# Transformer layer: attention between two half-step feed-forward blocks with block quantisation

A Trainium2 kernel in raw Bass, and a series of changes to it. Each change is traced through the code, then its result is given.

The kernel runs as a chain of phases, each with its own `Block` and semaphores; the residual `m.x`, the transposed weights and the row statistics stay in SBUF between phases. `ffn_phase` pipelines 64 row tiles: GPSIMD and the vector engine quantise, the tensor engine transposes and multiplies, and the scalar engine copies `ps_zT` and `ps_hT` to SBUF. `project_phase` splits queries and keys into three bf16 parts and stores them in DRAM. `attend_phase` loops over 64 heads with three `Q`/`K`/`V` slots and a ring of three PSUM banks, in which score maxima for later heads are computed while the current head is exponentiated. Within a phase the engines are ordered by counting semaphores whose thresholds are computed from the tile or head index.

## The inputs

The reference program's inputs, by name, type and shape:

~~~text
L0_attn_x: float32 [4, 2048, 256]
L0_attn_w_qkv: float32 [768, 256]
L0_attn_w_out: float32 [256, 256]
L0_ffn_w_gate: float32 [704, 256]
L0_ffn_w_up: float32 [704, 256]
L0_ffn_w_down: float32 [256, 704]
~~~

## The kernel

This version passes the check below. Parts that the changes do not touch are left out, as marked.

~~~python
from contextlib import ExitStack
import numpy as np
import concourse.bass as bass
from concourse import mybir
ALU = mybir.AluOpType
ACT = mybir.ActivationFunctionType
AX = mybir.AxisListType
F32 = mybir.dt.float32
BF16 = mybir.dt.bfloat16
I32 = mybir.dt.int32
P = 128
D = 256
I = 704
H = 16
DH = 16
B, S = 4, 2048
KT = S // P
NT = B * KT
KD = D // P
FC = 6
BLK = 16
HW = I // 2
LAST = I - (FC - 1) * P
EPS = 1e-5
EXPONENT = 0x7F800000
ROUNDER = 1.5 * 2.0**22
SHRINK = 1.0 + 2.0**-22
TINY = 1e-12
def blocks_of(ap):
    return ap.rearrange("p (b k) -> p b k", k=BLK)
def spread(scale, width):
    return scale.unsqueeze(2).broadcast_to([P, width // BLK, BLK])
def staged(eng, step, n, back, ahead, unroll=2):
    lo = -(-(back + 2) // unroll) * unroll
    hi = lo + (n - ahead - lo) // unroll * unroll
# ... lines 36 to 40 left out
    for i in range(hi, n + back):
        step(i, i % unroll, lambda k, i=i: 0 <= i + k < n)
def batches(eng, body):
    body(0)
    with eng.Fori(1, B) as b:
        body(b)
PAIRS = 6 * DH
ROWS = PAIRS + 3
LOADS = 6
def load_head(sp, m, Q, K, n, loaded):
    for s, dst, order in ((0, Q, ((0, 3, True), (1, 2, True), (2, 1, True))),
                          (1, K, ((0, 3, False), (0, 2, False), (0, 1, False)))):
        row = 0
        src = m.qk_parts[s].rearrange("a (g d) t -> a g d t", d=DH)
        for part, times, same in order:
            if same:
                ap = src[part:part + 1, n].broadcast_to([times, DH, S])
            else:
                ap = src[part:part + times, n]
            sp.dma_start(dst[row:row + times * DH, :], ap).then_inc(loaded, 16)
            row += times * DH
class Memory:
    pass
def weights_phase(nc, m, x, w_qkv, w_out, w_gate, w_up, w_down):
    GU = 2 * I // P
    W1, W2 = GU * D, KD * I
    with ExitStack() as ctx:
        def sb(name, shape, dt=F32):
            return ctx.enter_context(nc.sbuf_tensor(name, shape, dt))
        def sem(name):
            return ctx.enter_context(nc.semaphore(name))
# ... lines 72 to 79 left out
        NB = (W1 + W2) // BLK
        amax, scale, inv = (sb(n, [P, NB]) for n in ("w_amax", "w_scale", "w_inv"))
        ps = ctx.enter_context(nc.psum_tensor("w_ps", [P, 8, 512], F32))
# ... lines 83 to 88 left out
        ROUNDERS = 8
        gu_quantised, dn_step = sem("gate_up_quantised"), sem("w_down_step")
        DN_STEPS = 3
# ... lines 92 to 109 left out
        with nc.Block() as block:
            @block.sync
            def _(sp):
                sp.dma_start(gu3[:, 0:full, :], w_gate[0:full * P, :].rearrange("(r p) d -> p r d", p=P)).then_inc(gate_loaded, 16)
                sp.dma_start(gu3[0:half, full, :], w_gate[full * P:I, :]).then_inc(ffn_loaded, 16)
                sp.dma_start(gu3[half:P, full, :], w_up[0:half, :]).then_inc(ffn_loaded, 16)
                sp.dma_start(gu3[:, full + 1:GU, :], w_up[half:I, :].rearrange("(r p) d -> p r d", p=P)).then_inc(ffn_loaded, 16)
                sp.dma_start(dn3, w_down.rearrange("(r p) i -> p r i", p=P)).then_inc(ffn_loaded, 16)
                sp.dma_start(qkv_raw[:], w_qkv.rearrange("(r p) d -> p r d", p=P)).then_inc(proj_loaded, 16)
                sp.dma_start(out_raw[:], w_out.rearrange("(r p) d -> p r d", p=P)).then_inc(proj_loaded, 16)
                for b in range(B):
                    sp.dma_start(m.x[:, b * KT:(b + 1) * KT, :], x[b].rearrange("(p k) d -> p k d", k=KT)).then_inc(x_loaded[b], 16)
            @block.gpsimd
            def _(pool):
                nc.gpsimd.memset(m.ident[:], 0.0).then_inc(ident_zero, 1)
                nc.gpsimd.memset(m.ident_bf[:], 0.0).then_inc(ident_zero, 1)
                pool.wait_ge(ident_zero, 2)
                for t in (m.ident, m.ident_bf):
                    nc.gpsimd.affine_select(out=t[:], in_=t[:], compare_op=ALU.not_equal, fill=1.0, base=0,
                                            pattern=[[-1, P]], channel_multiplier=1).then_inc(ident_ready, 1)
                s_dn, r_dn = scaled[:, W1:], rounder[:, W1:]
                pool.wait_ge(dve_step, ROUNDERS)
                nc.gpsimd.tensor_tensor(s_dn, s_dn, r_dn, ALU.add).then_inc(dn_step, 1)
                pool.wait_ge(dn_step, 1)
                nc.gpsimd.tensor_tensor(s_dn, s_dn, r_dn, ALU.subtract).then_inc(dn_step, 1)
                pool.wait_ge(dn_step, 2)
                nc.gpsimd.tensor_tensor(blocks_of(dn), blocks_of(s_dn), spread(scale[:, W1 // BLK:], W2), ALU.mult).then_inc(dn_step, 1)
            @block.tensor
            def _(pe):
                pe.wait_ge(ident_ready, 2)
                pe.wait_ge(proj_loaded, 32)
                for j, (pieces, _, rows) in enumerate(jobs):
                    if j == first_quantised:
                        pe.wait_ge(gu_quantised, 1)
                    if j == first_down:
                        pe.wait_ge(dn_step, DN_STEPS)
                    if j >= 8:
                        pe.wait_ge(kept, j - 7)
                    for k, piece in enumerate(pieces):
                        last = nc.tensor.transpose(ps[0:rows, j % 8, k * P:(k + 1) * P], piece, m.ident[:])
                    last.then_inc(turned, 1)
            @block.scalar
            def _(act):
                for j, (pieces, to, rows) in enumerate(jobs):
                    act.wait_ge(turned, j + 1)
                    nc.scalar.copy(to, ps[0:rows, j % 8, 0:len(pieces) * P]).then_inc(kept, 1)
            @block.vector
            def _(dve):
# ... lines 158 to 162 left out
                W = W1 + W2
                W0 = full * D
                nc.vector.memset(m.w_dnT[LAST:P, FC - 1, :], 0.0)
                dve.wait_ge(gate_loaded, 16)
                nc.vector.tensor_reduce(amax[:, 0:W0 // BLK], blocks_of(raw[:, 0:W0]), AX.X, ALU.max, apply_absolute_value=True).then_inc(dve_step, 1)
                n[0] += 1
                dve.wait_ge(ffn_loaded, 64)
# ... lines 170 to 184 left out
def norm_phase(nc, m, tag):
    with ExitStack() as ctx:
        def sb(name):
            return ctx.enter_context(nc.sbuf_tensor(f"{name}_{tag}", [P, NT], F32))
        mean, diff, var, root, corr = (sb(n) for n in ("mean", "diff", "var", "root", "corr"))
        dve_step = ctx.enter_context(nc.semaphore(f"norm_step_{tag}"))
        rooted = ctx.enter_context(nc.semaphore(f"rooted_{tag}"))
        VAR_STEPS = 7
# ... lines 193 to 195 left out
            def _(dve):
                n = [0]
                def link(ins):
                    n[0] += 1
                    ins.then_inc(dve_step, 1)
                    dve.wait_ge(dve_step, n[0])
                link(nc.vector.tensor_tensor(mean[:], mean_e, mean_o, ALU.add))
                link(nc.vector.tensor_scalar(mean[:], mean[:], -0.5, None, ALU.mult))
                link(nc.vector.tensor_tensor(diff[:], mean_e, mean_o, ALU.subtract))
                link(nc.vector.tensor_tensor(diff[:], diff[:], diff[:], ALU.mult))
                link(nc.vector.tensor_tensor(var[:], m2_e, m2_o, ALU.add))
                link(nc.vector.scalar_tensor_tensor(out=var[:], in0=diff[:], scalar=D / 4.0, in1=var[:], op0=ALU.mult, op1=ALU.add))
                link(nc.vector.tensor_scalar(var[:], var[:], 1.0 / D, EPS, ALU.mult, ALU.add))
                dve.wait_ge(rooted, 1)
                link(nc.vector.reciprocal(m.rstd[:], root[:]))
                link(nc.vector.tensor_tensor(corr[:], var[:], m.rstd[:], ALU.mult))
                link(nc.vector.tensor_tensor(corr[:], corr[:], m.rstd[:], ALU.mult))
                link(nc.vector.tensor_scalar(corr[:], corr[:], -0.5, 1.5, ALU.mult, ALU.add))
                link(nc.vector.tensor_tensor(m.rstd[:], m.rstd[:], corr[:], ALU.mult))
                link(nc.vector.tensor_tensor(m.shift[:], mean[:], m.rstd[:], ALU.mult))
            @block.scalar
            def _(act):
                act.wait_ge(dve_step, VAR_STEPS)
                nc.scalar.activation(root[:], var[:], ACT.Sqrt).then_inc(rooted, 1)
def ffn_phase(nc, m, tag, out):
    with ExitStack() as ctx:
        def sb(name, shape, dt=F32):
            return ctx.enter_context(nc.sbuf_tensor(f"{name}_{tag}", shape, dt))
        def sem(name):
            return ctx.enter_context(nc.semaphore(f"{name}_{tag}"))
        def bank(name, shape):
            return ctx.enter_context(nc.psum_tensor(f"{name}_{tag}", shape, F32))
        XB, HB = D // BLK, I // BLK
# ... lines 229 to 251 left out
        AHEAD, LAG = 4, 3
        Z_STEPS = 3
        M_STEPS = 2
        PZ_STEPS = 3
        H_STEPS = 8
        gate = ps_gu[:, 0:2, 0:HW]
        up = ps_gu[:, 2:4, 0:HW]
        def halves(ap):
            return ap.rearrange("p (a i) -> p a i", a=2)
        def straight(step):
            for i in range(-AHEAD, NT + LAG + 1):
                step(i, i % 2, lambda k, i=i: 0 <= i + k < NT)
        with nc.Block() as block:
            @block.scalar
            def _(act):
                def step(i, q, live):
                    if live(1):
                        act.wait_ge(zT_turned, i + 2)
                        if live(-LAG):
                            act.wait_ge(hT_turned, i - LAG + 1)
                        if live(-1):
                            act.wait_ge(gu_done, i)
                        nc.scalar.copy(zT[:, 1 - q, :], ps_zT).then_inc(zT_kept, 1)
                    if live(-LAG):
                        act.wait_ge(hT_turned, i - LAG + 1)
                        if live(-LAG - 2):
                            act.wait_ge(dn_done, i - LAG - 1)
                        nc.scalar.copy(hT[:, 1 - q, :], ps_hT[:, 0:FC * P]).then_inc(hT_kept, 1)
                    if live(4):
                        if live(2):
                            act.wait_ge(z_scaled, i + 3)
                        nc.scalar.activation(z[:, q, :], m.x[:, i + 4, :], ACT.Identity,
# ... lines 284 to 291 left out
            def _(dve):
                def step(i, q, live):
# ... lines 294 to 296 left out
                    if z3:
                        dve.wait_ge(z_ready, i + 4)
                        nc.vector.tensor_reduce(zamax[:], blocks_of(z[:, 1 - q, :]), AX.X, ALU.max, apply_absolute_value=True).then_inc(z_step, 1)
                    if old:
                        dve.wait_ge(dn_done, i - LAG)
                        nc.vector.scalar_tensor_tensor(out=m.x[:, i - LAG - 1, :], in0=ps_dn[:, q, 0:D], scalar=0.5 / SHRINK**2,
                                                       in1=m.x[:, i - LAG - 1, :], op0=ALU.mult, op1=ALU.add).then_inc(x_done, 1)
                    if z3:
                        dve.wait_ge(z_step, (i + 3) * Z_STEPS + 1)
# ... lines 306 to 314 left out
                    if old and out is None:
                        dve.wait_ge(x_done, i - LAG)
                        nc.vector.bn_stats(m.stats[:, i - LAG - 1, :], m.x[:, i - LAG - 1, :])
                    if here:
                        link(1)
                        nc.vector.tensor_reduce(hamax[:], blocks_of(h[:]), AX.X, ALU.max, apply_absolute_value=True).then_inc(h_step, 1)
                    if here:
                        link(2)
# ... lines 323 to 331 left out
                    if z3:
                        dve.wait_ge(z_scaled, i + 4)
                        if live(2):
                            dve.wait_ge(pool_z, (i + 2) * PZ_STEPS + 2)
                        nc.vector.tensor_scalar(zM[:].bitcast(I32), zs[:, 1 - q, :].bitcast(I32), EXPONENT, None, ALU.bitwise_and).then_inc(m_step, 1)
                    if here:
                        link(5)
                        nc.vector.tensor_scalar(hM[:, q, :].bitcast(I32), hs[:, q, :].bitcast(I32), EXPONENT, None, ALU.bitwise_and).then_inc(h_step, 1)
                    if z3:
                        dve.wait_ge(m_step, (i + 3) * M_STEPS + 1)
# ... lines 342 to 350 left out
            def _(pool):
                def step(i, q, live):
                    if live(3):
                        pool.wait_ge(z_step, (i + 4) * Z_STEPS)
                        nc.gpsimd.tensor_tensor(blocks_of(zs[:, 1 - q, :]), blocks_of(z[:, 1 - q, :]), spread(zinv[:, 1 - q, :], D), ALU.mult).then_inc(z_scaled, 1)
                        pool.wait_ge(m_step, (i + 4) * M_STEPS)
                        nc.gpsimd.tensor_tensor(zr[:], zs[:, 1 - q, :], zM[:], ALU.add).then_inc(pool_z, 1)
                        pool.wait_ge(pool_z, (i + 3) * PZ_STEPS + 1)
                        nc.gpsimd.tensor_tensor(zr[:], zr[:], zM[:], ALU.subtract).then_inc(pool_z, 1)
                        pool.wait_ge(pool_z, (i + 3) * PZ_STEPS + 2)
                        if live(1):
                            pool.wait_ge(zT_turned, i + 2)
                        nc.gpsimd.tensor_tensor(blocks_of(zq[:, 1 - q, :]), blocks_of(zr[:]), spread(zscale[:, 1 - q, :], D), ALU.mult).then_inc(pool_z, 1)
                    if live(0):
                        pool.wait_ge(h_step, (i + 1) * H_STEPS)
                        if live(-1):
                            pool.wait_ge(hq_ready, i)
                        nc.gpsimd.tensor_tensor(hr[:], hs[:, q, :], hM[:, q, :], ALU.subtract).then_inc(hr_ready, 1)
                        pool.wait_ge(hr_ready, i + 1)
                        if live(-2):
                            pool.wait_ge(hT_turned, i - 1)
                        nc.gpsimd.tensor_tensor(blocks_of(hq[:, q, 0:I]), blocks_of(hr[:]), spread(hscale[:, q, :], I), ALU.mult).then_inc(hq_ready, 1)
                nc.gpsimd.memset(hq[:, :, I:], 0.0).then_inc(pad_set, 1)
                straight(step)
            @block.tensor
            def _(pe):
                def turn_z(i, q, live):
                    pe.wait_ge(pool_z, (i + 2) * PZ_STEPS)
                    if live(0):
                        pe.wait_ge(zT_kept, i + 1)
                    if live(-LAG - 1):
                        pe.wait_ge(hT_kept, i - LAG)
                    for k in range(KD):
                        last = nc.tensor.transpose(ps_zT[:, k * P:(k + 1) * P], zq[:, 1 - q, k * P:(k + 1) * P], m.ident[:])
                    last.then_inc(zT_turned, 1)
                def step(i, q, live):
                    first = isinstance(i, int) and i == 0
                    if live(1) and not first:
                        turn_z(i, q, live)
                    if live(-LAG):
                        pe.wait_ge(hq_ready, i - LAG + 1)
                        if live(-LAG - 1):
                            pe.wait_ge(hT_kept, i - LAG)
                        for c in range(FC):
                            last = nc.tensor.transpose(ps_hT[:, c * P:(c + 1) * P], hq[:, 1 - q, c * P:(c + 1) * P], m.ident[:])
                        last.then_inc(hT_turned, 1)
                    if live(0):
                        pe.wait_ge(zT_kept, i + 1)
                        if live(-1):
                            pe.wait_ge(h_step, (i - 1) * H_STEPS + 1)
# ... lines 401 to 405 left out
                    if first:
                        turn_z(i, q, live)
                    if live(-LAG):
                        pe.wait_ge(hT_kept, i - LAG + 1)
                        if live(-LAG - 2):
                            pe.wait_ge(x_done, i - LAG - 1)
                        for c in range(FC):
                            last = nc.tensor.matmul(ps_dn[:, 1 - q, 0:D], hT[:, 1 - q, c * P:(c + 1) * P], m.w_dnT[:, c, :],
                                                    start=(c == 0), stop=(c == FC - 1))
                        last.then_inc(dn_done, 1)
                pe.wait_ge(pad_set, 1)
                straight(step)
            if out is not None:
                @block.sync
                def _(sp):
                    G = 4
                    result = out.rearrange("b (p k) d -> b p k d", k=KT)
                    with sp.Fori(0, B) as b:
                        for j in range(KT // G):
                            sp.wait_ge(x_done, b * KT + (j + 1) * G)
                            sp.dma_start(result[b, :, j * G:(j + 1) * G, :],
                                         m.x[:, bass.ds(b * KT + j * G, G), :]).then_inc(stored, 16)
                    sp.wait_ge(stored, 16 * NT // G)
def project_phase(nc, m):
    C = 4
    NC = NT // C
    W = C * P
    MAX_FROM = NC // 2
    DUOS = 2 * KT // (NC - MAX_FROM)
    with ExitStack() as ctx:
        def sb(name, shape, dt=F32):
            return ctx.enter_context(nc.sbuf_tensor(name, shape, dt))
        def sem(name):
            return ctx.enter_context(nc.semaphore(name))
# ... lines 440 to 443 left out
        ps_T = ctx.enter_context(nc.psum_tensor("ps_yT", [P, KD, W], F32))
        ps_qk = ctx.enter_context(nc.psum_tensor("ps_qk", [P, 4, W], F32))
        ps_v = ctx.enter_context(nc.psum_tensor("ps_v", [P, C, D], F32))
# ... lines 447 to 450 left out
        STORES = 6
        duo_full, duo_used = sem("duo_full"), sem("duo_used")
        def chunks(eng, step):
            for i in range(-2, C):
                step(i, i % 2, lambda k, i=i: 0 <= i + k < NC, False)
# ... lines 456 to 461 left out
        with nc.Block() as block:
            @block.scalar
            def _(act):
                def step(i, q, live, maxima):
                    if live(1):
                        act.wait_ge(y_turned, i + 2)
                        if live(-1):
                            act.wait_ge(v_done, i)
                        nc.scalar.copy(yT[:, 1 - q], ps_T[:]).then_inc(yT_kept, 1)
                    if live(-1):
                        act.wait_ge(rested, i)
                        nc.scalar.copy(parts[:, 1 - q, 1], rest[:]).then_inc(middle, 1)
                    if live(2):
                        if live(1):
# ... lines 476 to 481 left out
                    if live(0):
                        act.wait_ge(qk_done, i + 1)
                        if live(-2):
                            act.wait_ge(parts_stored[q], (i // 2) * (16 * STORES) if isinstance(i, int) else (i - q) * (8 * STORES))
                        nc.scalar.copy(parts[:, q, 0], ps_qk[:]).then_inc(high, 1)
                chunks(act, step)
            @block.tensor
# ... lines 489 to 533 left out
            def _(dve):
                v_at = m.va.rearrange("p (b h k d) -> p b k h d", b=B, h=H, d=DH)
                def body(b, maxima):
                    for cc in range(NC // B):
                        if maxima:
                            for r in range(DUOS):
                                duo = (b - B // 2) * (NC // B * DUOS) + cc * DUOS + r
                                dve.wait_ge(duo_full, duo + 1)
                                at = m.mx0.rearrange("p t k -> p (t k)")[:, bass.ds(duo * 2, 2)]
                                nc.vector.tensor_reduce(at, ps_T[:], AX.X, ALU.max).then_inc(duo_used, 1)
                        dve.wait_ge(high, b * (NC // B) + cc + 1)
                        if not isinstance(b, int) or b >= 1 or cc >= 1:
                            dve.wait_ge(low, b * (NC // B) + cc)
                        nc.vector.tensor_tensor(rest[:], ps_qk[:], parts[:, cc % 2, 0], ALU.subtract).then_inc(rested, 1)
                        dve.wait_ge(v_done, b * (NC // B) + cc + 1)
                        for j in range(C):
                            last = nc.vector.tensor_copy(v_at[:, b, cc * C + j], ps_v[:, j].rearrange("p (h d) -> p h d", d=DH))
                        last.then_inc(v_kept, 1)
                for b in range(B // 2):
                    body(b, False)
                with dve.Fori(B // 2, B) as b:
                    body(b, True)
            @block.gpsimd
            def _(pool):
                with pool.Fori(0, NC - 1, 2) as i:
                    for q in range(2):
                        pool.wait_ge(middle, i + q + 1)
                        nc.gpsimd.tensor_tensor(parts[:, q, 2], rest[:], parts[:, q, 1], ALU.subtract).then_inc(low, 1)
            @block.sync
            def _(sp):
                def store(b):
                    for cc in range(NC // B):
                        sp.wait_ge(low, b * (NC // B) + cc + 1)
                        for s in range(2):
                            for part in range(3):
                                rows = m.qk_parts[s, part].rearrange("(b f p) t -> b p f t", b=B, p=P)
                                sp.dma_start(rows[b, :, :, cc * W:(cc + 1) * W],
                                             parts[:, cc % 2, part, 2 * s:2 * s + 2, :]).then_inc(parts_stored[cc % 2], 16)
                store(0)
                for q in range(2):
                    sp.wait_ge(parts_stored[q], 16 * STORES * NC // B // 2)
                load_head(sp, m, m.Q0, m.K0, 0, m.qk_loaded0)
                with sp.Fori(1, B) as b:
                    store(b)
                for q in range(2):
                    sp.wait_ge(parts_stored[q], 16 * STORES * NC // 2)
def attend_phase(nc, m):
    NH = B * H
    SLOTS = 3
    UNITS = 64
    LEAD = 16
    HALF = S // 2
    STRIP = 32
    RING = 3
    FILLS = UNITS + 2
    MAX_AT = 11
    NEG_AT = 13
    OUT_AT = 3
    ORDER = ((True, 0), (False, 0), (True, 1), (False, 1), (False, 2), (True, 2), (False, 3), (True, 3))
    with ExitStack() as ctx:
        def sb(name, shape, dt=F32):
            return ctx.enter_context(nc.sbuf_tensor(name, shape, dt))
        def sem(name):
            return ctx.enter_context(nc.semaphore(name))
        Q = [m.Q0] + [sb(f"Q{s}", [ROWS, S], BF16) for s in range(1, SLOTS)]
        K = [m.K0] + [sb(f"K{s}", [ROWS, S], BF16) for s in range(1, SLOTS)]
        V = [sb(f"V{s}", [P, KT, 32]) for s in range(SLOTS)]
        probs = sb("probs", [P, 4, HALF])
        OT = sb("OT", [P, 512])
        mx = sb("mx", [P, SLOTS, KT, 4])
        neg, neg_rest, zeros = (sb(n, [P, KT]) for n in ("neg_max", "neg_max_rest", "zeros"))
        neg_padded = sb("neg_parts", [P, P], BF16)
        neg_parts = neg_padded[:, 0:3 * KT].rearrange("p (a t) -> p a t", t=KT)
        neg_T = sb("neg_T", [3 * KT, P], BF16)
        denom = sb("inv_sum", [P, 4, 4])
        ps_s = ctx.enter_context(nc.psum_tensor("ps_s", [P, 2, HALF], F32))
        ps_o = ctx.enter_context(nc.psum_tensor("ps_o", [P, 512], F32))
        ps_b = ctx.enter_context(nc.psum_tensor("ps_b", [P, RING, 512], F32))
        qk_loaded = [m.qk_loaded0] + [sem(f"qk_loaded{s}") for s in range(1, SLOTS)]
        v_ready, ones_set = sem("v_ready"), sem("ones_set")
        bank_full, bank_free = sem("bank_full"), sem("bank_free")
        neg_ready, neg_step, neg_loaded = sem("neg_ready"), sem("neg_step"), sem("neg_loaded")
        scored, exped, pv_done = sem("scored"), sem("exped"), sem("pv_done")
        o_kept, inv_done, rows_set = sem("o_kept"), sem("inv_done"), sem("rows_of_ones_set")
        NEG_STEPS, NEG_LOADS = 4, 3
        def heads(eng, body, tail):
            for g in range(NH):
                body(g, g % SLOTS)
            tail()
        FILLS_AHEAD = 1 + LEAD
        def fills_before(g):
            if not isinstance(g, int) or g < NH - 1:
                return g * FILLS + FILLS_AHEAD - (1 if known(g, 1) else 0)
            return (NH - 1) * FILLS + FILLS_AHEAD - 1 - LEAD + (g - (NH - 1))
        def fills_to_neg(n):
            if isinstance(n, int) and n == 0:
# ... lines 630 to 645 left out
        with nc.Block() as block:
            @block.sync
            def _(sp):
                def neg_rows(n, s):
                    sp.wait_ge(bank_free, fills_to_neg(n))
                    for k in range(3):
                        sp.dma_start(Q[s][PAIRS + k:PAIRS + k + 1, :].rearrange("o (t q) -> o t q", q=P),
                                     neg_T[k * KT:(k + 1) * KT, :]).then_inc(neg_loaded, 16)
                def body(g, s):
                    if not isinstance(g, int) or g + 2 < NH:
                        if known(g, 1):
                            sp.wait_ge(scored, g * 2 * KT)
                            load_head(sp, m, Q[(s + 2) % SLOTS], K[(s + 2) % SLOTS], g + 2, qk_loaded[(s + 2) % SLOTS])
                    if not isinstance(g, int) or g + 1 < NH:
                        neg_rows(g + 1, (s + 1) % SLOTS)
                for n in range(1, SLOTS):
                    load_head(sp, m, Q[n], K[n], n, qk_loaded[n])
                neg_rows(0, 0)
                heads(sp, body, lambda: None)
            @block.gpsimd
            def _(pool):
                def keep(n, s):
                    nc.gpsimd.tensor_copy(V[s][:, :, 0:DH], m.va.rearrange("p (g k d) -> p g k d", k=KT, d=DH)[:, n]).then_inc(v_ready, 1)
                def minus_max(n):
# ... lines 670 to 678 left out
                    nc.gpsimd.tensor_tensor(neg_parts[:, 2], neg_rest[:], neg_parts[:, 1], ALU.subtract).then_inc(neg_step, 1)
                def body(g, s):
                    if known(g, 1) and (not isinstance(g, int) or g + 2 < NH):
                        pool.wait_ge(pv_done, g * KT)
                        keep(g + 2, (s + 2) % SLOTS)
                    if not isinstance(g, int) or g + 1 < NH:
                        pool.wait_ge(neg_step, (g + 1) * NEG_STEPS)
                        minus_max(g + 1)
# ... lines 687 to 689 left out
                for s in range(SLOTS):
                    nc.gpsimd.memset(K[s][PAIRS:ROWS, :], 1.0).then_inc(rows_set, 1)
                    pool.wait_ge(rows_set, s + 1)
                    nc.gpsimd.memset(V[s][:, :, DH:DH + 1], 1.0)
# ... lines 694 to 698 left out
            def _(act):
                def keep_o(g):
                    act.wait_ge(pv_done, g * KT)
                    if known(g, 2):
                        act.wait_ge(inv_done, g - 1)
                    nc.scalar.copy(OT[:], ps_o[:]).then_inc(o_kept, 1)
                def body(g, s):
                    for kt in range(KT):
                        for half in range(2):
                            act.wait_ge(scored, g * 2 * KT + 2 * kt + half + 1)
                            if known(g, 1) or kt >= 2:
                                act.wait_ge(pv_done, g * KT + kt - 1)
                            nc.scalar.activation(probs[:, (2 * kt + half) % 4, :], ps_s[:, half, :], ACT.Exp,
                                                 scale=float(DH) ** -0.5).then_inc(exped, 1)
                        if kt == 0 and known(g, 1):
                            keep_o(g)
                heads(act, body, lambda: keep_o(NH))
            @block.vector
            def _(dve):
                def unit(ring, s, k):
                    n, bank = ring.next()
                    dve.wait_ge(bank_full, n + 1)
                    nc.vector.tensor_reduce(mx[:, s, k // 4, bass.ds(k % 4, 1)], ps_b[:, bank, :], AX.X, ALU.max).then_inc(bank_free, 1)
                def minus_max(ring, n, s):
                    dve.wait_ge(bank_free, ring.n)
                    dve.wait_ge(neg_step, n * NEG_STEPS)
                    nc.vector.tensor_reduce(neg[:], mx[:, s], AX.X, ALU.max, negate=True).then_inc(neg_ready, 1)
                def keep_neg(ring, n):
                    at, bank = ring.next()
                    dve.wait_ge(bank_full, at + 1)
                    if known(n, 1):
                        dve.wait_ge(neg_loaded, n * 16 * NEG_LOADS)
                    nc.vector.tensor_copy(neg_T[:], ps_b[0:3 * KT, bank].bitcast(BF16)[:, 0:P]).then_inc(bank_free, 1)
                def normalise(ring, g):
                    at, bank = ring.next()
                    o = ps_b[:, bank].rearrange("p (j c d) -> p j c d", j=4, c=4)
                    dve.wait_ge(bank_full, at + 1)
                    dve.wait_ge(bank_free, at)
                    nc.vector.reciprocal(denom[:], o[:, :, :, DH]).then_inc(inv_done, 1)
# ... lines 738 to 743 left out
                ahead = Ring(0, 0)
                nc.vector.tensor_reduce(neg[:], m.mx0, AX.X, ALU.max, negate=True).then_inc(neg_ready, 1)
                keep_neg(ahead, 0)
                for k in range(LEAD):
                    unit(ahead, 1, k)
                def body(g, s):
                    ring = ring_of(g)
                    more, more2 = (not isinstance(g, int) or g + d < NH for d in (1, 2))
                    for kt in range(KT):
                        for j in range(4):
                            k = LEAD + 4 * kt + j
                            if k < UNITS and more:
                                unit(ring, (s + 1) % SLOTS, k)
                            if k >= UNITS and more2:
                                unit(ring, (s + 2) % SLOTS, k - UNITS)
                        if kt == OUT_AT and known(g, 1):
                            normalise(ring, g)
                        if kt == MAX_AT and more:
                            minus_max(ring, g + 1, (s + 1) % SLOTS)
                        if kt == NEG_AT and more:
                            keep_neg(ring, g + 1)
                heads(dve, body, lambda: normalise(ring_of(NH), NH))
            @block.tensor
            def _(pe):
                def take(ring):
                    n, bank = ring.next()
                    if not isinstance(n, int) or n >= RING:
                        pe.wait_ge(bank_free, n - RING + 1)
                    return bank
                def unit(ring, n, s, k):
                    if k == 0:
                        if not known(n, SLOTS):
                            pe.wait_ge(rows_set, n + 1)
                        pe.wait_ge(qk_loaded[s], 16 * LOADS * (n // SLOTS + 1) if isinstance(n, int) else (n - s) * (16 * LOADS // SLOTS) + 16 * LOADS)
                    qt, kb = k // 4, k % 4
                    bank = take(ring)
                    for j in range(0, P, STRIP):
                        last = nc.tensor.matmul(ps_b[j:j + STRIP, bank, :], Q[s][0:PAIRS, qt * P + j:qt * P + j + STRIP],
                                                K[s][0:PAIRS, kb * 512:(kb + 1) * 512], start=True, stop=True)
                    last.then_inc(bank_full, 1)
                def turn_neg(ring, n):
                    pe.wait_ge(neg_step, (n + 1) * NEG_STEPS)
                    bank = take(ring)
                    nc.tensor.transpose(ps_b[:, bank].bitcast(BF16)[:, 0:P], neg_padded[:], m.ident_bf[:]).then_inc(bank_full, 1)
                def turn_o(ring, g):
                    pe.wait_ge(o_kept, g)
                    bank = take(ring)
                    for j in range(4):
                        last = nc.tensor.transpose(ps_b[:, bank, j * P:(j + 1) * P], OT[:, j * P:(j + 1) * P], m.ident[:])
                    last.then_inc(bank_full, 1)
                def values(g, s, kt):
                    pe.wait_ge(exped, g * 2 * KT + 2 * kt + 2)
                    if kt == 0:
                        pe.wait_ge(v_ready, g + 1)
# ... lines 798 to 804 left out
                def body(g, s):
# ... lines 806 to 808 left out
                    for kt in range(KT):
                        for maxima, c in ORDER:
                            if maxima:
                                k = LEAD + 4 * kt + c
                                if k < UNITS and more:
                                    unit(ring, g + 1, (s + 1) % SLOTS, k)
                                if k >= UNITS and more2:
                                    unit(ring, g + 2, (s + 2) % SLOTS, k - UNITS)
                                continue
                            half = c // 2
                            if c % 2 == 0 and (known(g, 1) or kt >= 1):
                                pe.wait_ge(exped, g * 2 * KT + 2 * kt + half - 1)
                            for j in range(0, P, STRIP):
                                last = nc.tensor.matmul(ps_s[j:j + STRIP, half, (c % 2) * 512:(c % 2 + 1) * 512],
                                                        K[s][:, kt * P + j:kt * P + j + STRIP],
                                                        Q[s][:, c * 512:(c + 1) * 512], start=True, stop=True)
                            if c % 2:
                                last.then_inc(scored, 1)
                        if kt > 0:
                            values(g, s, kt - 1)
                        elif known(g, 1):
                            values(g - 1, (s + 2) % SLOTS, KT - 1)
                        if kt == OUT_AT and known(g, 1):
                            turn_o(ring, g)
                        if kt == NEG_AT and more:
                            turn_neg(ring, g + 1)
                def tail():
                    values(NH - 1, (NH - 1) % SLOTS, KT - 1)
                    turn_o(ring_of(NH), NH)
# ... lines 838 to 843 left out
def merge_phase(nc, m):
    G = 4
    NG = NT // G
    with ExitStack() as ctx:
        def sb(name, shape, dt=F32):
            return ctx.enter_context(nc.sbuf_tensor(name, shape, dt))
        def sem(name):
            return ctx.enter_context(nc.semaphore(name))
        a = sb("a", [P, 2, G, H, DH])
        aT = sb("aT", [P, 2, G * KD, P])
        ps_T = ctx.enter_context(nc.psum_tensor("ps_aT", [P, 2, G * KD, P], F32))
        ps_y = ctx.enter_context(nc.psum_tensor("ps_y", [P, 2, G, D], F32))
        a_ready, a_turned, aT_kept = sem("a_ready"), sem("a_turned"), sem("aT_kept")
        y_done, x_done = sem("y_done"), sem("x2_done")
        with nc.Block() as block:
            @block.gpsimd
            def _(pool):
                heads = m.va.rearrange("p (b h k d) -> p b k h d", b=B, h=H, d=DH)
                def body(b):
                    for j in range(NG // B):
                        i = b * (NG // B) + j
                        if not isinstance(b, int) or j >= 2:
                            pool.wait_ge(a_turned, i - 1)
                        for t in range(G):
                            last = nc.gpsimd.tensor_copy(a[:, j % 2, t], heads[:, b, j * G + t])
                        last.then_inc(a_ready, 1)
                batches(pool, body)
            @block.tensor
            def _(pe):
                def step(i, q, live):
                    if live(1):
                        pe.wait_ge(a_ready, i + 2)
                        if live(-1):
                            pe.wait_ge(aT_kept, i)
                        for t in range(G):
                            flat = a[:, 1 - q, t].rearrange("p h d -> p (h d)")
                            for k in range(KD):
                                last = nc.tensor.transpose(ps_T[:, 1 - q, t * KD + k, :], flat[:, k * P:(k + 1) * P], m.ident[:])
                        last.then_inc(a_turned, 1)
                    if live(0):
                        pe.wait_ge(aT_kept, i + 1)
                        if live(-2):
                            pe.wait_ge(x_done, i - 1)
                        for t in range(G):
                            for k in range(KD):
                                last = nc.tensor.matmul(ps_y[:, q, t, :], aT[:, q, t * KD + k, :], m.w_outT[:, k, :],
                                                        start=(k == 0), stop=(k == KD - 1))
                        last.then_inc(y_done, 1)
                staged(pe, step, NG, 2, 1)
            @block.scalar
            def _(act):
                def step(i, q, live):
                    if live(0):
                        act.wait_ge(a_turned, i + 1)
                        if live(-2):
                            act.wait_ge(y_done, i - 1)
                        nc.scalar.copy(aT[:, q], ps_T[:, q]).then_inc(aT_kept, 1)
                staged(act, step, NG, 2, 0)
            @block.vector
            def _(dve):
                def step(i, q, live):
                    if live(0):
                        dve.wait_ge(y_done, i + 1)
                        tiles = m.x[:, bass.ds(i * G, G), :]
                        nc.vector.tensor_tensor(tiles, ps_y[:, q], tiles, ALU.add).then_inc(x_done, 1)
                        dve.wait_ge(x_done, i + 1)
                        for t in range(G):
                            nc.vector.bn_stats(m.stats[:, i * G + t, :], m.x[:, i * G + t, :])
                staged(dve, step, NG, 2, 0)
def program(nc, x, w_qkv, w_out, w_gate, w_up, w_down, out, qk_parts):
    with ExitStack() as ctx:
        def sb(name, shape, dt=F32):
            return ctx.enter_context(nc.sbuf_tensor(name, shape, dt))
        m = Memory()
        m.x = sb("x_res", [P, NT, D])
        m.va = sb("v_then_heads", [P, NT * D])[:]
        m.w_guT = sb("w_guT", [P, KD, 2 * I])
        m.w_dnT = sb("w_dnT", [P, FC, D])
        m.w_qkvT = sb("w_qkvT", [P, KD, 3 * D])
        m.w_outT = sb("w_outT", [P, KD, D])
        m.ident = sb("ident", [P, P])
        m.ident_bf = sb("ident_bf", [P, P], BF16)
        m.stats = sb("stats", [P, NT, 6])
        m.rstd, m.shift = sb("rstd", [P, NT]), sb("shift", [P, NT])
        m.qk_parts = qk_parts
        m.qk_loaded0 = ctx.enter_context(nc.semaphore("qk_loaded0"))
        weights_phase(nc, m, x, w_qkv, w_out, w_gate, w_up, w_down)
        norm_phase(nc, m, "n1")
        ffn_phase(nc, m, "f1", None)
        norm_phase(nc, m, "n2")
        with ExitStack() as heads_only:
            m.Q0, m.K0 = (heads_only.enter_context(nc.sbuf_tensor(n, [ROWS, S], BF16)) for n in ("Q0", "K0"))
# ... lines 936 to 941 left out
INS = ["L0_attn_x", "L0_attn_w_qkv", "L0_attn_w_out", "L0_ffn_w_gate", "L0_ffn_w_up", "L0_ffn_w_down"]
def kernel(**inputs):
    import concourse.bacc as bacc
    from concourse.bass_utils import run_bass_kernel_spmd
    nc = bacc.Bacc("TRN2", target_bir_lowering=False, num_devices=1)
    arrays, args = {}, []
    for name in INS:
        a = np.ascontiguousarray(inputs[name])
        arrays[f"in_{name}"] = a
        args.append(nc.dram_tensor(f"in_{name}", a.shape, mybir.dt.from_np(a.dtype), kind="ExternalInput").ap())
    out = nc.dram_tensor("out", (B, S, D), F32, kind="ExternalOutput").ap()
    qk_parts = nc.dram_tensor("qk_parts_dram", (2, 3, B * H * DH, S), BF16, kind="Internal").ap()
    program(nc, *args, out, qk_parts)
    result = run_bass_kernel_spmd(nc, [arrays], core_ids=[0])
    return result.results[0]["out"]
~~~

## The check

Each version is built for the chip and then run in the instruction-level simulator with its race detector on. The run must end, and the outputs must be finite and agree with the reference within bounds. A version can fail by a data race (a PSUM bank conflict among them), a semaphore race, a deadlock, NaN or inf, wrong values, a read of memory that it has not written, or a refusal by the build. The simulator fills memory that was never written with NaN and refuses most reads of bytes that still belong to an earlier tile.

## Change 1, to the kernel above

This one passes the check and is taken as given; a later change starts from it.

~~~diff
--- before.py
+++ after.py
@@ -415,9 +415,12 @@
                         last.then_inc(dn_done, 1)
                 pe.wait_ge(pad_set, 1)
                 straight(step)
-            if out is not None:
-                @block.sync
-                def _(sp):
+            @block.sync
+            def _(sp):
+                if out is None:
+                    sp.dma_start(m.w_ffn_home, m.w_ffn[:]).then_inc(stored, 16)
+                    sp.wait_ge(stored, 16)
+                else:
                     G = 4
                     result = out.rearrange("b (p k) d -> b p k d", k=KT)
                     with sp.Fori(0, B) as b:
@@ -617,7 +620,12 @@
         o_kept, inv_done, rows_set = sem("o_kept"), sem("inv_done"), sem("rows_of_ones_set")
         NEG_STEPS, NEG_LOADS = 4, 3
         def heads(eng, body, tail):
-            for g in range(NH):
+            for g in range(2):
+                body(g, g)
+            with eng.Fori(2, NH - 2 - SLOTS + 1, SLOTS) as g:
+                for u in range(SLOTS):
+                    body(g + u, (2 + u) % SLOTS)
+            for g in range(NH - 2, NH):
                 body(g, g % SLOTS)
             tail()
         FILLS_AHEAD = 1 + LEAD
@@ -855,7 +863,12 @@
         ps_y = ctx.enter_context(nc.psum_tensor("ps_y", [P, 2, G, D], F32))
         a_ready, a_turned, aT_kept = sem("a_ready"), sem("a_turned"), sem("aT_kept")
         y_done, x_done = sem("y_done"), sem("x2_done")
+        w_loaded = sem("ffn_w_back")
         with nc.Block() as block:
+            @block.sync
+            def _(sp):
+                sp.dma_start(m.w_ffn[:], m.w_ffn_home).then_inc(w_loaded, 16)
+                sp.wait_ge(w_loaded, 16)
             @block.gpsimd
             def _(pool):
                 heads = m.va.rearrange("p (b h k d) -> p b k h d", b=B, h=H, d=DH)
@@ -910,15 +923,17 @@
                         for t in range(G):
                             nc.vector.bn_stats(m.stats[:, i * G + t, :], m.x[:, i * G + t, :])
                 staged(dve, step, NG, 2, 0)
-def program(nc, x, w_qkv, w_out, w_gate, w_up, w_down, out, qk_parts):
+def program(nc, x, w_qkv, w_out, w_gate, w_up, w_down, out, qk_parts, w_ffn_home):
     with ExitStack() as ctx:
         def sb(name, shape, dt=F32):
             return ctx.enter_context(nc.sbuf_tensor(name, shape, dt))
         m = Memory()
         m.x = sb("x_res", [P, NT, D])
         m.va = sb("v_then_heads", [P, NT * D])[:]
-        m.w_guT = sb("w_guT", [P, KD, 2 * I])
-        m.w_dnT = sb("w_dnT", [P, FC, D])
+        m.w_ffn = sb("w_ffn", [P, KD * 2 * I + FC * D])
+        m.w_guT = m.w_ffn[:, 0:KD * 2 * I].rearrange("p (k i) -> p k i", k=KD)
+        m.w_dnT = m.w_ffn[:, KD * 2 * I:].rearrange("p (c d) -> p c d", d=D)
+        m.w_ffn_home = w_ffn_home
         m.w_qkvT = sb("w_qkvT", [P, KD, 3 * D])
         m.w_outT = sb("w_outT", [P, KD, D])
         m.ident = sb("ident", [P, P])
@@ -951,6 +966,7 @@
         args.append(nc.dram_tensor(f"in_{name}", a.shape, mybir.dt.from_np(a.dtype), kind="ExternalInput").ap())
     out = nc.dram_tensor("out", (B, S, D), F32, kind="ExternalOutput").ap()
     qk_parts = nc.dram_tensor("qk_parts_dram", (2, 3, B * H * DH, S), BF16, kind="Internal").ap()
-    program(nc, *args, out, qk_parts)
+    w_ffn_home = nc.dram_tensor("w_ffn_dram", (P, KD * 2 * I + FC * D), F32, kind="Internal").ap()
+    program(nc, *args, out, qk_parts, w_ffn_home)
     result = run_bass_kernel_spmd(nc, [arrays], core_ids=[0])
     return result.results[0]["out"]
~~~

## Change 2, on top of change 1

~~~diff
--- before.py
+++ after.py
@@ -598,9 +598,10 @@
             return ctx.enter_context(nc.sbuf_tensor(name, shape, dt))
         def sem(name):
             return ctx.enter_context(nc.semaphore(name))
-        Q = [m.Q0] + [sb(f"Q{s}", [ROWS, S], BF16) for s in range(1, SLOTS)]
-        K = [m.K0] + [sb(f"K{s}", [ROWS, S], BF16) for s in range(1, SLOTS)]
-        V = [sb(f"V{s}", [P, KT, 32]) for s in range(SLOTS)]
+        slots = m.w_ffn[0:ROWS, :].bitcast(BF16)
+        Q = [m.Q0[:]] + [slots[:, (2 * s - 2) * S:(2 * s - 1) * S] for s in range(1, SLOTS)]
+        K = [m.K0[:]] + [slots[:, (2 * s - 1) * S:2 * s * S] for s in range(1, SLOTS)]
+        V = [m.w_qkvT[:].rearrange("p k f -> p (k f)").rearrange("p (s t c) -> p s t c", s=SLOTS, c=32)[:, s] for s in range(SLOTS)]
         probs = sb("probs", [P, 4, HALF])
         OT = sb("OT", [P, 512])
         mx = sb("mx", [P, SLOTS, KT, 4])
@@ -620,12 +621,7 @@
         o_kept, inv_done, rows_set = sem("o_kept"), sem("inv_done"), sem("rows_of_ones_set")
         NEG_STEPS, NEG_LOADS = 4, 3
         def heads(eng, body, tail):
-            for g in range(2):
-                body(g, g)
-            with eng.Fori(2, NH - 2 - SLOTS + 1, SLOTS) as g:
-                for u in range(SLOTS):
-                    body(g + u, (2 + u) % SLOTS)
-            for g in range(NH - 2, NH):
+            for g in range(NH):
                 body(g, g % SLOTS)
             tail()
         FILLS_AHEAD = 1 + LEAD
~~~

The change places `Q` and `K` slots 1 and 2 inside `w_ffn` and all `V` slots inside `w_qkvT`, and unrolls `heads` again. Two things are to be checked: whether `w_ffn` and `w_qkvT` hold nothing still needed during `attend_phase` that is not restored before its next use, and whether the slot views are disjoint, fit their tensors and are written wherever they are read.

`m.w_guT` and `m.w_dnT` are views of `w_ffn` and serve `ffn_phase`. The first `ffn_phase` copies all 4352 columns to `w_ffn_home` and waits for the full 16. `merge_phase`, which follows attention, loads the same 128 by 4352 region back and waits on `w_loaded`, so whatever the slots left is overwritten before the second feed-forward block. `w_qkvT` holds projection weights; attention takes its queries, keys and values from `m.qk_parts` and `m.va`, and merge multiplies by `m.w_outT`. Nothing needed later is lost.

As bf16, `w_ffn` has 8704 columns. Slot 1 takes 0:2048 for `Q` and 2048:4096 for `K`; slot 2 takes 4096:6144 and 6144:8192. `w_qkvT` has 2 * 768 = 1536 columns, exactly 3 * 16 * 32, so each `V[s]` owns 512. The views are disjoint and fit. `load_head` writes 3 + 2 + 1 groups of 16 rows, 96, into each `Q` and `K`; `memset` fills `K` rows 96 to 98, and three DMAs in `neg_rows` fill those of `Q`. In `V`, `keep` writes columns 0 to 15 and a `memset` column 16. The unrolled `body(g, g % SLOTS)` picks the matching slot.

Verdict: it passes the check.

Result: the version passed the check.

## Change 3, to the kernel above

~~~diff
--- before.py
+++ after.py
@@ -267,11 +267,9 @@
                 def step(i, q, live):
                     if live(1):
                         act.wait_ge(zT_turned, i + 2)
-                        if live(-LAG):
-                            act.wait_ge(hT_turned, i - LAG + 1)
                         if live(-1):
                             act.wait_ge(gu_done, i)
-                        nc.scalar.copy(zT[:, 1 - q, :], ps_zT).then_inc(zT_kept, 1)
+                        nc.scalar.copy(zT[:, 1 - q, :], ps_zT[:, 0:KD * P]).then_inc(zT_kept, 1)
                     if live(-LAG):
                         act.wait_ge(hT_turned, i - LAG + 1)
                         if live(-LAG - 2):
~~~

The change drops the scalar engine's wait on `hT_turned` before its copy into `zT` and slices that copy's source as `ps_zT[:, 0:KD * P]`. Two things are to be checked: whether the transposes into `ps_hT` cannot touch a PSUM bank that the scalar engine is reading through `ps_zT`, and whether the slice covers exactly the columns that `turn_z` writes.

PSUM has eight banks of 512 fp32 columns. `ps_gu` is used as four banks and `ps_dn` as two, which leaves two banks, 1024 columns, for the 768 columns of `ps_hT` and the 256 of `ps_zT`. Two of the six chunks of `ps_hT` therefore share a bank with `ps_zT`, at whichever end of the two banks it lies.

At i = 3, `turn_z` raises `zT_turned` to 5. The tensor engine then waits only for `hq_ready` 1, since `live(-LAG - 1)` is false, and transposes tile 0 into `ps_hT`. The scalar engine at i = 3 waits for `zT_turned` 5 and `gu_done` 3, both met by work in front of those transposes, and reads `ps_zT`. Its wait for `hT_turned` 1 now stands only after that read. The tensor engine has asked for `zT_kept` 4, the previous copy, so neither side waits for the other. The Trainium skill ("PSUM — Partial Sum Buffer") makes such a write and read a collision that can corrupt the read, even on different columns.

The slice `0:KD * P` is 256 columns, exactly what `turn_z` writes for k = 0 and 1. The unordered bank access alone is the data race.

Verdict: it fails with a data race.

Result: the version failed with a data race.

~~~text
PsumBankConflict: PSUM bank conflict (core 0): Activation READ(ps_T_f1) and the earlier PE WRITE(ps_T_f1) both use PSUM bank 5, partitions 0-31, and nothing orders them: the earlier instruction is PE instruction #90 and engine Activation is only synchronized with PE instructions through #84. Two engines may not access one 2048-byte PSUM bank within the same 32-partition quadrant at the same time, reads included and whether or not their bytes overlap (here partitions 0-127 on PE and 0-127 on Activation): the bank is one single-ported RAM per partition and the hardware does not arbitrate. On trn2 the NEFF runs to completion and NRT reports TRAINIUM_NC_ERROR_TYPE_PSUM_COLLISION (NRT_EXEC_COMPLETED_WITH_ERR, code 1004), a colliding read can return corrupted data and a colliding Activation or DVE write is mostly dropped; measured for every pairing of a PE write, an Activation read or write and a DVE read or write in one block, clean across quadrants and across banks. Order the two with a semaphore wait, or put them on different banks. (neuron-cc's scheduler fences such pairs, in a pass concourse does not run; Tile serializes the accesses to each PSUM bank.)
[cut]
~~~

## Change 4, to the kernel above

~~~diff
--- before.py
+++ after.py
@@ -378,8 +378,6 @@
                     pe.wait_ge(pool_z, (i + 2) * PZ_STEPS)
                     if live(0):
                         pe.wait_ge(zT_kept, i + 1)
-                    if live(-LAG - 1):
-                        pe.wait_ge(hT_kept, i - LAG)
                     for k in range(KD):
                         last = nc.tensor.transpose(ps_zT[:, k * P:(k + 1) * P], zq[:, 1 - q, k * P:(k + 1) * P], m.ident[:])
                     last.then_inc(zT_turned, 1)
~~~

The change removes the tensor engine's wait on `hT_kept` from `turn_z`, ahead of the transposes into `ps_zT`. Two things are to be checked: whether the scalar engine's preceding copy out of `ps_hT` is ordered before those transposes wherever the two share a PSUM bank, and whether that order holds at the ends of the range, where `live(-LAG)` and `live(-LAG - 1)` change value.

`turn_z` at step i writes `ps_zT` for tile i + 1. The preceding scalar copy out of `ps_hT` is that of tile i - 4, made in scalar step i - 1, and it raises `hT_kept` to i - 3. In that scalar step it follows the `zT` copy, so `pe.wait_ge(zT_kept, i + 1)` does not cover it. Tensor step i - 1, however, ends with `pe.wait_ge(hT_kept, i - LAG + 1)` in front of the `ps_dn` matmuls, and with i - 1 substituted its threshold is i - 3. The Trainium skill ("TensorE: Matmul & The Clock Gate") states that matmuls start in program order, and transposes are matmuls. The copy is therefore finished before `turn_z` writes any bank the two share.

The removed wait was live for 0 <= i - 4 < 64. The remaining one, in step i - 1, is guarded by `live(-LAG)`, the same inequality. At i = 3 no `ps_hT` copy precedes `turn_z`, because tile 0 is transposed after it. At i = 0 the late `turn_z` call also precedes every `ps_hT` write. At the top, `live(1)` stops `turn_z` at i = 62, where step 61 has already waited for `hT_kept` 59. The order holds throughout.

Verdict: it passes the check.

Result: the version passed the check.
